# A change to a kernel

A Trainium2 kernel in raw Bass. Each change is traced through the code before it is run; then its result is given, and at the end why.

## The inputs

From the reference program:

~~~python
kernel_name = 'mk_decoder_preln_d1_seqx_r4_de9f5f'
~~~

The reference program's inputs, by name, type and shape:

~~~text
x: float32 [16, 128, 256]
ctx_512: float32 [16, 128, 128]
L0_attn_Wq: float32 [8, 16, 256, 64]
L0_attn_bq: float32 [8, 16, 64]
L0_attn_Wk: float32 [8, 16, 256, 64]
L0_attn_bk: float32 [8, 16, 64]
L0_attn_Wv: float32 [8, 16, 256, 64]
L0_attn_bv: float32 [8, 16, 64]
L0_attn_Wo: float32 [8, 1024, 256]
L0_attn_bo: float32 [8, 256]
L0_attn_ln1_s: float32 [8, 256]
L0_attn_ln1_b: float32 [8, 256]
L0_attn_W1: float32 [8, 256, 1024]
L0_attn_b1: float32 [8, 1024]
L0_attn_W2: float32 [8, 1024, 256]
L0_attn_b2: float32 [8, 256]
L0_attn_ln2_s: float32 [8, 256]
L0_attn_ln2_b: float32 [8, 256]
L0_xattn_Wq: float32 [256, 256]
L0_xattn_bq: float32 [256]
L0_xattn_Wk: float32 [128, 256]
L0_xattn_bk: float32 [256]
L0_xattn_Wv: float32 [128, 256]
L0_xattn_bv: float32 [256]
L0_xattn_Wo: float32 [256, 256]
L0_xattn_bo: float32 [256]
L0_ffn_gate_w: float32 [8, 256]
L0_ffn_shared_gate: float32 [512, 256]
L0_ffn_shared_up: float32 [512, 256]
L0_ffn_shared_down: float32 [256, 512]
L0_ffn_r_gate: float32 [8, 512, 256]
L0_ffn_r_up: float32 [8, 512, 256]
L0_ffn_r_down: float32 [8, 256, 512]
~~~

## The kernel

This version passes the check below. Parts that the changes do not touch are left out, as marked.

~~~python
from contextlib import ExitStack
import concourse.bass as bass
from concourse import mybir
F32 = mybir.dt.float32
F32R = mybir.dt.float32r
U32 = mybir.dt.uint32
I32 = mybir.dt.int32
ALU = mybir.AluOpType
ACT = mybir.ActivationFunctionType
AX = mybir.AxisListType
P = 128
SEQS, SEQ, D = 16, 128, 256
KD = D // P
LAYERS, HEADS, HK, F = 8, 16, 64, 1024
HC = F // P
TS = 4
# ... lines 17 to 25 left out
def bcast(ap, n):
    return ap.unsqueeze(1).to_broadcast([ap.shape[0], n, ap.shape[1]])
# ... lines 28 to 34 left out
def attention_stack(nc, X, ident, x, Wq, bq, Wk, bk, Wv, bv, Wo, bo, s1, c1, W1, b1, W2, b2, s2, c2):
    with ExitStack() as ctx:
        def sb(name, shape, dt=F32):
            return ctx.enter_context(nc.sbuf_tensor(name, shape, dt))
        def sem(name):
            return ctx.enter_context(nc.semaphore(name))
        WHI = sb("WHI", [P, HC, 3, KD, P], F32R)
        WLO = sb("WLO", [P, HC, 3, KD, P], F32R)
# ... lines 43 to 48 left out
        BNEG = sb("BNEG", [P, 3, HC])
# ... lines 50 to 85 left out
        x_in = [sem(f"x_in{k}") for k in range(2)]
        staged = [sem(f"staged{s}") for s in range(RING)]
        ba_in = [sem(f"ba_in{h}") for h in range(2)]
        bo_in, b1_in, b2_in, wo_in, w2_in, ln1_in, ln2_in = (
            sem(n) for n in ("bo_in", "b1_in", "b2_in", "wo_in", "w2_in", "ln1_in", "ln2_in"))
        k_mm, v_mm, q_mm, y_mm, yt_mm, x1t_mm, h_mm, z_mm, zt_mm, xt_mm = (
            sem(n) for n in ("k_mm", "v_mm", "q_mm", "y_mm", "yt_mm", "x1t_mm", "h_mm", "z_mm", "zt_mm", "xt_mm"))
        b_neg, clipped, ex, log, inv, y_act, x1_hi, h_act, z_act, xt_hi = (
            sem(n) for n in ("b_neg", "clipped", "ex", "log", "inv", "y_act", "x1_hi", "h_act", "z_act", "xt_hi"))
        snap, kf, wq, kv_mul, sums, stat, denom, residue, recip, xt_lo, x1_lo = (
            sem(n) for n in ("snap", "kf", "wq", "kv_mul", "sums", "stat", "denom", "residue", "recip", "xt_lo", "x1_lo"))
        res1, mv1, x0, n1, res2, mv2, n2, mv0 = (
            sem(n) for n in ("res1", "mv1", "x0", "n1", "res2", "mv2", "n2", "mv0"))
        half_set, w_hi, w_lo, r1, r2, xn_s, xn, r0 = (
            sem(n) for n in ("half_set", "w_hi", "w_lo", "r1", "r2", "xn_s", "xn", "r0"))
        att, att_s, x1, x1_s = (sem(n) for n in ("att", "att_s", "x1", "x1_s"))
# ... lines 102 to 110 left out
        def _(sp):
# ... lines 112 to 134 left out
            def load_ln(dst, scale, bias, layer, done):
                sp.dma_start(dst[:, 0, :], scale[bass.ds(layer, 1), :].to_broadcast([P, D])).then_inc(done, 16)
                sp.dma_start(dst[:, 1, :], bias[bass.ds(layer, 1), :].to_broadcast([P, D])).then_inc(done, 16)
# ... lines 138 to 166 left out
            for t in range(TILES):
                sp.dma_start(X[:, t * TS:(t + 1) * TS, :],
                             x[t * TS:(t + 1) * TS, :, :].rearrange("b s d -> s b d")).then_inc(x_in[min(t, 1)], 16)
# ... lines 170 to 190 left out
        def _(pool):
            def split_piece(layer, k, first):
                s = k % RING
                pool.wait_ge(staged[s], staged_value(layer, k))
                if k < HC:
                    hi, lo = (w[:, k, :, :, :].rearrange("p m c n -> p (m c n)") for w in (WHI, WLO))
                    if not first:
                        pool.wait_ge(v_mm, layer * TILES * HC + (k + 1 - HC))
                    src = STAGE[:, s, :]
                else:
                    m = 2 * (k - HC)
                    hi, lo = (w[:, m:m + 2, :, :].rearrange("p m c n -> p (m c n)") for w in (W1HI, W1LO))
# ... lines 203 to 205 left out
                nc.gpsimd.tensor_tensor(hi, src, ONE[:, :].to_broadcast(src.shape), ALU.mult).then_inc(w_hi, 1)
                pool.wait_ge(w_hi, layer * PIECES + (k + 1))
                nc.gpsimd.tensor_tensor(lo, src, hi.bitcast(F32), ALU.subtract).then_inc(w_lo, 1)
            def rstd(out, var, eps, var_sem, var_value, done, value):
                pool.wait_ge(var_sem, var_value)
                nc.gpsimd.tensor_tensor(out, var, eps[:, 0:out.shape[1]], ALU.add).then_inc(done, 1)
# ... lines 212 to 218 left out
            def normed_input(l, t):
# ... lines 220 to 225 left out
                nc.gpsimd.tensor_tensor(r, r, bcast(LN2P[:, 0, :], TS), ALU.mult).then_inc(xn_s, 1)
                pool.wait_ge(xn_s, g + 1)
                nc.gpsimd.tensor_tensor(X[:, t * TS:(t + 1) * TS, :], r, bcast(LN2P[:, 1, :], TS),
                                        ALU.add).then_inc(xn, 1)
            def slot(l, t, load=False):
                g = l * TILES + t
                tile, more = exists(l, t) and at_least(l, t, 0), exists(l, t + 1)
# ... lines 233 to 242 left out
                if tile:
# ... lines 244 to 248 left out
                    nc.gpsimd.tensor_tensor(r, r, bcast(LN1P[:, 0, :], TS), ALU.mult).then_inc(x1_s, 1)
                    pool.wait_ge(x1_s, g + 1)
                    nc.gpsimd.tensor_tensor(r, r, bcast(LN1P[:, 1, :], TS), ALU.add).then_inc(x1, 1)
# ... lines 252 to 254 left out
            for k in range(HC):
                if k % 2 == 0:
                    t = k // 2
                    bs = slice(t * TS, (t + 1) * TS)
# ... lines 259 to 270 left out
        def _(pe):
# ... lines 272 to 329 left out
            def slot(l, t):
# ... lines 331 to 334 left out
                tile, more = exists(l, t) and at_least(l, t, 0), exists(l, t + 1)
# ... lines 336 to 403 left out
        def _(act):
            def clip_keys(l, t, p):
# ... lines 406 to 417 left out
                for i in range(2):
                    act.wait_ge(k_mm, 2 * n + i + 1)
                    nc.scalar.activation(EX[:, b, 2 + i, :], PS[:, KB + i, :], ACT.Relu, scale=-1.0,
                                         bias=BNEG[:, 0, 2 * p + i:2 * p + i + 1])
            def clip_queries(l, t, p):
                n, b = (l * TILES + t) * PAIRS + p, p % 2
                for i in range(2):
                    act.wait_ge(q_mm, 2 * n + i + 1)
                    ins = nc.scalar.activation(EX[:, b, 4 + i, :], PS[:, QB + i, :], ACT.Relu, scale=-1.0,
                                               bias=BNEG[:, 2, 2 * p + i:2 * p + i + 1])
# ... lines 428 to 455 left out
            def input_hi(j):
                act.wait_ge(xt_mm, j + 1)
                nc.scalar.copy(XTHI[:, :, :], PS[:, KB:KB + 2, :]).then_inc(xt_hi, 1)
# ... lines 459 to 465 left out
            def hidden(l, t, g, between):
                if t == 0:
                    act.wait_ge(b1_in, (l + 1) * 16)
                for m in range(HC):
                    act.wait_ge(h_mm, g * HC + (m + 1))
                    nc.scalar.activation(H[:, m, :], PS[:, QB + m % 4, :], ACT.Gelu_apprx_tanh,
                                         bias=B1[:, m:m + 1]).then_inc(h_act, 1)
                    if between is not None:
                        weigh(*between, (m,))
            def slot(l, t):
# ... lines 476 to 478 left out
                tile, more = exists(l, t) and at_least(l, t, 0), exists(l, t + 1)
# ... lines 480 to 505 left out
                if tile:
                    act.wait_ge(x1t_mm, g + 1)
                    nc.scalar.copy(X1HI[:, :, :], PS[:, KB:KB + 2, :]).then_inc(x1_hi, 1)
# ... lines 509 to 513 left out
                if tile:
                    hidden(tl, tt, g, (nl, nt, 2) if more else None)
                elif more:
# ... lines 517 to 522 left out
            with act.Fori(0, LAYERS - 1, 1) as l:
# ... lines 524 to 528 left out
        def _(dve):
            def by_seq(ap):
                return ap.rearrange("p c (b s) -> p (c b) s", b=TS)
            def features(l, t, p):
                n, b = (l * TILES + t) * PAIRS + p, p % 2
                dve.wait_ge(ex, n + 1)
                nc.vector.tensor_scalar(EX[:, b, 2:6, :], EX[:, b, 2:6, :], -1.0, 1.0, ALU.add, ALU.add).then_inc(snap, 1)
# ... lines 536 to 538 left out
                for i in range(2):
                    c = 2 * p + i
                    nc.vector.scalar_tensor_tensor(EX[:, b, 2 + i, :], PS[:, KB + i, :], BUP[:, 0, c:c + 1],
                                                   EX[:, b, 2 + i, :], ALU.add, ALU.max).then_inc(kf, 1)
                for i in range(2):
                    c = 2 * p + i
                    nc.vector.scalar_tensor_tensor(EX[:, b, 4 + i, :], PS[:, QB + i, :], BUP[:, 2, c:c + 1],
                                                   EX[:, b, 4 + i, :], ALU.add, ALU.max).then_inc(wq, 1)
            def sums_of(l, t, p, normed1=None):
                n, b = (l * TILES + t) * PAIRS + p, p % 2
                for i in range(2):
                    c = 2 * p + i
                    dve.wait_ge(v_mm, 2 * n + i + 1)
                    dve.wait_ge(kf, 2 * n + i + 1)
                    nc.vector.scalar_tensor_tensor(EX[:, b, i, :], PS[:, VB + i, :], BA[:, 1, c:c + 1],
                                                   EX[:, b, 2 + i, :], ALU.add, ALU.mult).then_inc(kv_mul, 1)
                if normed1 is not None:
                    normed(*normed1)
                dve.wait_ge(kv_mul, 2 * n + 2)
                nc.vector.tensor_reduce(SUMS[:, b, :], by_seq(EX[:, b, 0:4, :]), AX.X, ALU.add).then_inc(sums, 1)
            def denominators(l, t, p):
# ... lines 560 to 562 left out
                nc.vector.tensor_scalar(sumk, sumk, TINY, 1.0 / EPS_ATT, ALU.max, ALU.mult).then_inc(stat, 1)
# ... lines 564 to 568 left out
                nc.vector.tensor_tensor(q, q, spread(ES[:, b, :], SEQ), ALU.add).then_inc(denom, 1)
                if at_least(l, t, 1) or p > 1:
                    dve.wait_ge(att, n - 1)
                nc.vector.scalar_tensor_tensor(CC[:, b, :], kvs, 1.0 / EPS_ATT, ES[:, b, :], ALU.mult,
                                               ALU.mult).then_inc(stat, 1)
                dve.wait_ge(stat, n * 4 + 3)
                nc.vector.tensor_tensor(CE[:, b, :], CC[:, b, :], ES[:, b, :], ALU.mult).then_inc(stat, 1)
            def newton(l, t, p):
                n, b = (l * TILES + t) * PAIRS + p, p % 2
                dve.wait_ge(inv, n + 1)
                nc.vector.tensor_tensor(EX[:, b, 4:6, :], EX[:, b, 4:6, :], INV[:, b, :, :], ALU.mult).then_inc(residue, 1)
                dve.wait_ge(residue, n + 1)
                nc.vector.scalar_tensor_tensor(INV[:, b, :, :], EX[:, b, 4:6, :], 2.0, INV[:, b, :, :], ALU.subtract,
                                               ALU.mult).then_inc(recip, 1)
            def input_lo(j):
                dve.wait_ge(xt_hi, j + 1)
                nc.vector.tensor_tensor(XTLO[:, :, :], PS[:, KB:KB + 2, :], XTHI[:, :, :].bitcast(F32),
                                        ALU.subtract).then_inc(xt_lo, 1)
            def hidden_lo(g):
                dve.wait_ge(x1_hi, g + 1)
                nc.vector.tensor_tensor(X1LO[:, :, :], PS[:, KB:KB + 2, :], X1HI[:, :, :].bitcast(F32),
                                        ALU.subtract).then_inc(x1_lo, 1)
            def residual(w, value, mm, add, res):
                dve.wait_ge(mm, value)
                nc.vector.tensor_tensor(R[:, w, :, :], Ytm[:, :, :], add, ALU.add).then_inc(res, 1)
# ... lines 594 to 603 left out
            def normed(w, value, means, rstds, done, i):
                dve.wait_ge(rstds, 2 * value)
                dve.wait_ge(means, 2 * value)
                for b in range(TS):
                    ins = nc.vector.tensor_scalar(R[:, w, b, :], R[:, w, b, :], MV[:, i, b, 0:1], RSTD[:, i, b:b + 1],
                                                  ALU.subtract, ALU.mult)
                ins.then_inc(done, 1)
            def slot(l, t):
# ... lines 612 to 614 left out
                tile, more = exists(l, t) and at_least(l, t, 0), exists(l, t + 1)
# ... lines 616 to 624 left out
                if more:
# ... lines 626 to 636 left out
                if more:
# ... lines 638 to 641 left out
                if more:
# ... lines 643 to 656 left out
            def norm_input(t):
                dve.wait_ge(r0, 2 * t + 2)
                dve.wait_ge(mv0, 2 * t + 2)
                for b in range(t * TS, (t + 1) * TS):
                    ins = nc.vector.tensor_scalar(X[:, b, :], X[:, b, :], MV0[:, b, 0:1], RSTD0[:, b:b + 1],
                                                  ALU.subtract, ALU.mult)
                ins.then_inc(x0, 1)
            def input_statistics(t):
                if t < 2:
                    dve.wait_ge(x_in[t], 16 if t == 0 else 16 * (TILES - 1))
# ... lines 667 to 684 left out
            with dve.Fori(0, LAYERS - 1, 1) as l:
# ... lines 686 to 689 left out
XH, XK = 16, 16
CH = P // XK
CTX = 128
# ... lines 693 to 696 left out
class FeedForward:
    def __init__(self, nc, ctx):
        def sb(name, shape):
            return ctx.enter_context(nc.sbuf_tensor(name, shape, F32))
# ... lines 701 to 706 left out
        self.rows_in = nc.dram_tensor("rows_in", (ROWS, D), F32, kind="Internal").ap()
        self.rows_out = nc.dram_tensor("rows_out", (ROWS, D), F32, kind="Internal").ap()
        self.shared_in, self.routed_in, self.zero_set, self.zeroed = (
            ctx.enter_context(nc.semaphore(n)) for n in ("shared_in", "routed_in", "zero_set", "zeroed"))
def cross_attention(nc, X, ident, ffn, a, x, ctx_in, Wq, bq, Wk, bk, Wv, bv, Wo, bo):
    with ExitStack() as ctx:
        def sb(name, shape, dt=F32):
            return ctx.enter_context(nc.sbuf_tensor(name, shape, dt))
# ... lines 715 to 721 stand in the diff
        WOX = sb("XWO", [P, KD, D])
        BQ = sb("XBQ", [P, KD])
# ... lines 724 to 741 stand in the diff
        ET = sb("XET", [P, 2, CH, SEQ])
        RD = sb("XRD", [P, 2, CH])
        O = sb("XO", [P, 2, D])
        OT = sb("XOT", [P, 2, KD, P])
        S = ctx.enter_context(nc.psum_tensor("XS", [P, 2, CH * SEQ], F32))
        PT = ctx.enter_context(nc.psum_tensor("XPT", [P, CH * SEQ], F32))
        A = ctx.enter_context(nc.psum_tensor("XA", [P, 512], F32))
# ... lines 749 to 769 stand in the diff
            sp.dma_start(WOX[:, :, :], Wo.rearrange("(c p) n -> p c n", p=P)).then_inc(w_in, 16)
            load_inputs(1)
            sp.dma_start(BQ[:, :], bq.rearrange("(c p) -> p c", p=P), allow_slow_non_contiguous=True).then_inc(bias_in, 16)
            sp.dma_start(BK[:, :], bk.rearrange("(c p) -> p c", p=P), allow_slow_non_contiguous=True).then_inc(bias_in, 16)
            sp.dma_start(BV[:, :], bv.unsqueeze(0).to_broadcast([P, D])).then_inc(bias_in, 16)
            sp.dma_start(BOX[:, :], bo.unsqueeze(0).to_broadcast([P, D])).then_inc(bias_in, 16)
            def rows(w):
                return w.rearrange("(c p) n -> p c n", p=P)
            sp.dma_start(ffn.GT[:, :, :], rows(a["L0_ffn_gate_w"]), allow_slow_non_contiguous=True
                         ).then_inc(ffn.shared_in, 16)
            for m, n in enumerate(("gate", "up")):
                sp.dma_start(ffn.SGU[:, m, :, :], rows(a["L0_ffn_shared_" + n])).then_inc(ffn.shared_in, 16)
            sp.dma_start(ffn.SD[:, :, :], rows(a["L0_ffn_shared_down"])).then_inc(ffn.shared_in, 16)
            sp.wait_ge(ffn.zero_set, 1)
            sp.dma_start(ffn.rows_in[:, :].rearrange("(u p) d -> p u d", p=P), bcast(ffn.ZERO[:, :], RT)
                         ).then_inc(ffn.zeroed, 16)
            for e in range(a["L0_ffn_r_gate"].shape[0]):
# ... lines 787 to 804 stand in the diff
                nc.gpsimd.tensor_scalar(RSTD[:, bs], MV[:, bs, 1], 1e-5, None, ALU.add).then_inc(v0, 1)
# ... lines 806 to 827 stand in the diff
            return b, not (known and b == 0), not (known and b >= SEQS - 1), not (known and b >= SEQS - 2)
        def steps(engine, run):
            for j in range(2):
                run(0, j)
            with engine.Fori(1, SEQS // 2 - 1, 1) as i:
                for j in range(2):
                    run(i, j)
            for j in range(2):
                run(SEQS // 2 - 1, j)
        @block.tensor
        def _(pe):
            def turn_inputs(b, j):
                pe.wait_ge(z, b + 1)
# ... lines 841 to 849 stand in the diff
                                           start=True, stop=True)
                for c in range(KD):
                    for kc in range(KD):
                        ins = nc.tensor.matmul(A[:, c * P:(c + 1) * P], WQ[:, kc, c * P:(c + 1) * P], ZT[:, j, kc, :],
# ... lines 854 to 871 stand in the diff
                pe.wait_ge(e, u + 1)
                if not (type(b) is int and u < 1):
                    pe.wait_ge(et, u)
                for h in range(CH):
                    ins = nc.tensor.transpose(PT[:, h * SEQ:(h + 1) * SEQ], E[:, c, h, :], ident[:, :])
                ins.then_inc(pt_mm, 1)
            def weigh(b, j, c):
# ... lines 879 to 881 left out
                if not (type(b) is int and u < 1):
                    pe.wait_ge(o, u)
                for h in range(CH):
                    ins = nc.tensor.matmul(B[:, h * (XK + 1):(h + 1) * (XK + 1)], ET[:, c, h, :], V1[:, j, c * CH + h, :],
                                           start=True, stop=True)
                ins.then_inc(pv_mm, 1)
            def turn_output(b, j, outputs):
                pe.wait_ge(o, outputs)
                for kc in range(KD):
                    ins = nc.tensor.transpose(B[:, 256 + kc * P:256 + (kc + 1) * P], O[:, j, kc * P:(kc + 1) * P],
                                              ident[:, :])
                ins.then_inc(ot_mm, 1)
            def project(b, j):
                pe.wait_ge(ot, b + 1)
                for kc in range(KD):
                    ins = nc.tensor.matmul(B[:, 256:512], OT[:, j, kc, :], WOX[:, kc, :], start=(kc == 0),
                                           stop=(kc == KD - 1))
                ins.then_inc(p_mm, 1)
# ... lines 900 to 928 stand in the diff
            steps(pe, run)
            turn_output(SEQS - 1, 1, SEQS * KD)
            project(SEQS - 1, 1)
        @block.scalar
# ... lines 933 to 948 stand in the diff
                nc.scalar.activation(E[:, c, :, :], E[:, c, :, :], ACT.Exp, scale=XK ** -0.5).then_inc(e, 1)
            def turned_weights(b, c):
                act.wait_ge(pt_mm, b * KD + (c + 1))
                nc.scalar.copy(ET[:, c, :, :], PT[:, :].rearrange("p (h s) -> p h s", h=CH)).then_inc(et, 1)
            def turned_output(b, j):
                act.wait_ge(ot_mm, b + 1)
                nc.scalar.copy(OT[:, j, :, :], B[:, 256:512].rearrange("p (c t) -> p c t", c=KD)).then_inc(ot, 1)
# ... lines 956 to 964 stand in the diff
                    turned_output(b - 1, k)
                if after:
                    weights(b + 1, 0)
                if after2:
                    inputs(b + 2, j)
            act.wait_ge(bias_in, 64)
            inputs(0, 0)
            qk(0, 0)
            inputs(1, 1)
            weights(0, 0)
            steps(act, run)
            turned_output(SEQS - 1, 1)
        @block.vector
        def _(dve):
# ... lines 979 to 987 stand in the diff
                                        BV[:, :].rearrange("p (h k) -> p h k", h=XH), ALU.add).then_inc(v1, 1)
            def shifted(b, c):
                u = b * KD + c
                dve.wait_ge(s_mm, u + 1)
                scores = S[:, c, :].rearrange("p (h s) -> p h s", h=CH)
                nc.vector.tensor_reduce(MX[:, c, :], scores, AX.X, ALU.max).then_inc(mx, 1)
                dve.wait_ge(mx, u + 1)
                nc.vector.tensor_tensor(E[:, c, :, :], scores, spread(MX[:, c, :], SEQ), ALU.subtract).then_inc(sh, 1)
            def output(b, j, c):
                u = b * KD + c
                dve.wait_ge(pv_mm, u + 1)
                out = B[:, 0:CH * (XK + 1)].rearrange("p (h k) -> p h k", h=CH)
                nc.vector.reciprocal(RD[:, c, :], out[:, :, XK]).then_inc(rd, 1)
                dve.wait_ge(rd, u + 1)
                nc.vector.tensor_tensor(O[:, j, c * P:(c + 1) * P].rearrange("p (h k) -> p h k", h=CH),
                                        out[:, :, 0:XK], spread(RD[:, c, :], XK), ALU.mult).then_inc(o, 1)
            def update(b):
                dve.wait_ge(p_mm, b + 1)
                dve.wait_ge(ob, b + 1)
                nc.vector.tensor_tensor(X[:, b, :], X[:, b, :], B[:, 256:512], ALU.add).then_inc(upd, 1)
            def run(i, j):
# ... lines 1009 to 1014 stand in the diff
                    values(b + 1, k)
                if after2:
                    normed(b + 2, j)
                if before:
                    update(b - 1)
                if after:
                    shifted(b + 1, 0)
# ... lines 1022 to 1028 stand in the diff
                    ins = nc.vector.bn_stats(ST[:, b, :], X[:, b, :])
                ins.then_inc(prep, 1)
                dve.wait_ge(prep, 3 * k + 2)
                for b in range(bs.start, bs.stop):
                    ins = nc.vector.bn_aggr(MV[:, b, :], ST[:, b, :])
                ins.then_inc(prep, 1)
            prepare(0)
            dve.wait_ge(r0, 1)
            dve.wait_ge(prep, 3)
            normed(0, 0)
# ... lines 1039 to 1044 stand in the diff
            dve.wait_ge(prep, 6)
            steps(dve, run)
            update(SEQS - 1)
def mixture(nc, X, ident, out, ffn):
    with ExitStack() as ctx:
        EID = ctx.enter_context(nc.sbuf_tensor("EID", [P, RT], I32))
        ROW = ctx.enter_context(nc.sbuf_tensor("ROW", [P, SEQS], U32))
        PSX = ctx.enter_context(nc.psum_tensor("PSX", [P, 8, 512], F32))
        route(nc, X, ident, ffn, EID, ROW, PSX)
        experts(nc, ident, ffn, EID, PSX)
        combine(nc, X, ffn.rows_out, ROW, out)
def route(nc, X, ident, ffn, EID, ROW, PSX):
    with ExitStack() as ctx:
        def sb(name, shape, dt=F32):
            return ctx.enter_context(nc.sbuf_tensor(name, shape, dt))
        def sem(name):
            return ctx.enter_context(nc.semaphore(name))
# ... lines 1062 to 1091 left out
        consts, before_set, v0, r0, xs, scattered = (
            sem(n) for n in ("rconsts", "before_set", "rv0", "rr0", "rxs", "scattered"))
        zt_mm, lg_mm, pre_mm, g_mm, u_mm, o_mm = (
            sem(n) for n in ("rzt_mm", "lg_mm", "pre_mm", "rg_mm", "ru_mm", "ro_mm"))
        zg, sc, sg = (sem(n) for n in ("zg", "sc", "rsg"))
        prep, zn, step, oh, row, mxl, hs, upd = (
            sem(n) for n in ("rprep", "rzn", "rstep", "roh", "rrow", "rmxl", "rhs", "rupd"))
        block = ctx.enter_context(nc.Block())
        @block.gpsimd
        def _(pool):
# ... lines 1102 to 1105 left out
            nc.gpsimd.iota(IOTE[:, :, :], pattern=[[0, SEQS], [1, E]], base=0, channel_multiplier=0,
                           allow_small_or_imprecise_dtypes=True)
            nc.gpsimd.iota(IOT128[:, :, :], pattern=[[0, E], [P, SEQS]], base=0, channel_multiplier=0,
                           allow_small_or_imprecise_dtypes=True)
            nc.gpsimd.iota(IOTU[:, :, :], pattern=[[1, RT], [0, E]], base=0, channel_multiplier=0,
# ... lines 1111 to 1113 left out
            nc.gpsimd.affine_select(out=BEFORE[:, :], in_=BEFORE[:, :], compare_op=ALU.is_ge, fill=0.0, base=-1,
                                    pattern=[[1, P]], channel_multiplier=-1).then_inc(before_set, 1)
            pool.wait_ge(prep, 2)
            nc.gpsimd.tensor_scalar(RSTD[:, :], MV[:, :, 1], 1e-5, None, ALU.add).then_inc(v0, 1)
            pool.wait_ge(v0, 1)
            nc.gpsimd.tensor_tensor(RSTD[:, :], RSTD[:, :], HALF[:, :], ALU.pow).then_inc(r0, 1)
            pool.wait_ge(sc, 1)
            pool.wait_ge(zt_mm, TILES)
            for b in range(SEQS):
                ins = nc.gpsimd.tensor_tensor(ZN[:, b, :], ZN[:, b, :], SC[:, b:b + 1].to_broadcast([P, D]), ALU.mult)
# ... lines 1124 to 1127 left out
            for b in range(SEQS):
                pool.indirect_dma_start(out=ffn.rows_in[:, :], out_offset=bass.IndirectOffsetOnAxis(ROW[:, b:b + 1], 0),
# ... lines 1130 to 1132 left out
        def _(pe):
            def turn_rows(q):
# ... lines 1135 to 1137 left out
                for kc in range(KD):
                    for b in range(TS):
                        ins = nc.tensor.transpose(PSX[:, 2 + 2 * (q % 2) + kc, b * P:(b + 1) * P],
                                                  ZN[:, q * TS + b, kc * P:(kc + 1) * P], ident[:, :])
                ins.then_inc(zt_mm, 1)
            def logits(q):
                pe.wait_ge(zg, q + 1)
                for b in range(TS):
                    s = q * TS + b
                    for kc in range(KD):
                        ins = nc.tensor.matmul(PSX[:, 6, s * E:(s + 1) * E], ZG[:, q, kc, b * P:(b + 1) * P],
                                               GT[:, kc, :], start=(kc == 0), stop=(kc == KD - 1))
                return ins
            def gate_up(q, c):
                n = q * FC + c
                for m, (done, read) in enumerate(((g_mm, sg), (u_mm, hs))):
                    if n >= 2:
                        pe.wait_ge(read, n - 1)
                    for kc in range(KD):
                        ins = nc.tensor.matmul(PSX[:, 2 + 2 * (c % 2) + m, :], SGU[:, m, kc, c * P:(c + 1) * P],
                                               ZG[:, q, kc, :], start=(kc == 0), stop=(kc == KD - 1))
# ... lines 1159 to 1194 left out
        def _(act):
            for q in range(TILES):
                act.wait_ge(zt_mm, q + 1)
                nc.scalar.copy(ZG[:, q, :, :], PSX[:, 2 + 2 * (q % 2):4 + 2 * (q % 2), :]).then_inc(zg, 1)
# ... lines 1199 to 1207 left out
        def _(dve):
# ... lines 1209 to 1215 left out
            dve.wait_ge(r0, 1)
            dve.wait_ge(prep, 2)
            for q in range(TILES):
                for b in range(q * TS, (q + 1) * TS):
                    ins = nc.vector.tensor_scalar(ZN[:, b, :], X[:, b, :], MV[:, b, 0:1], RSTD[:, b:b + 1], ALU.subtract,
                                                  ALU.mult)
# ... lines 1222 to 1233 left out
            then(nc.vector.scalar_tensor_tensor(PICK[:, :, :], PICK[:, :, :], float(E), IOTE[:, :, :], ALU.mult, ALU.add))
# ... lines 1235 to 1238 left out
            for b in range(SEQS):
                then(nc.vector.tensor_tensor(BASE[:, b + 1, :], BASE[:, b, :], TOTS[:, b, :], ALU.add))
            then(nc.vector.tensor_tensor(MORE[:, :, :], spread(BASE[:, SEQS, :], SEQS), IOT128[:, :, :], ALU.is_gt))
            then(nc.vector.tensor_reduce(NT[:, :], MORE[:, :, :], AX.X, ALU.add))
            for e in range(E):
                then(nc.vector.tensor_tensor(START[:, e + 1:e + 2], START[:, e:e + 1], NT[:, e:e + 1], ALU.add))
            then(nc.vector.tensor_tensor(PAST[:, :, :], bcast(START[:, 1:E + 1], RT), IOTU[:, :, :], ALU.is_le))
            then(nc.vector.tensor_reduce(EIDF[:, :], PAST[:, :, :], AX.X, ALU.add))
            then(nc.vector.tensor_scalar(EID[:, :], EIDF[:, :], float(E - 1), None, ALU.min))
            then(nc.vector.tensor_scalar(RB[:, :], START[:, 0:E], float(P), None, ALU.mult))
            then(nc.vector.tensor_tensor(POS[:, :, :], BASE[:, 0:SEQS, :], bcast(RB[:, :], SEQS), ALU.add))
            then(nc.vector.tensor_tensor(POS[:, :, :], POS[:, :, :], PSX[:, 7, 0:P].rearrange("p (b e) -> p b e", e=E),
                                         ALU.add))
            dve.wait_ge(oh, 1)
            then(nc.vector.tensor_tensor(POS[:, :, :], POS[:, :, :], OH[:, :, :], ALU.mult))
            then(nc.vector.tensor_reduce(POSF[:, :], POS[:, :, :], AX.X, ALU.add))
            nc.vector.tensor_copy(ROW[:, :], POSF[:, :]).then_inc(row, 1)
            def gated(q, c):
# ... lines 1257 to 1261 left out
                nc.vector.tensor_tensor(HS[:, c, :], SGS[:, c % 2, :], PSX[:, 3 + 2 * (c % 2), :],
                                        ALU.mult).then_inc(hs, 1)
            def added(q):
                dve.wait_ge(o_mm, q + 1)
                for b in range(2):
                    x2 = X[:, q * TS + 2 * b:q * TS + 2 * b + 2, :]
                    ins = nc.vector.tensor_tensor(x2, x2, PSX[:, b, :].rearrange("p (s d) -> p s d", s=2), ALU.add)
# ... lines 1269 to 1275 left out
def experts(nc, ident, ffn, EID, PSX):
    with ExitStack() as ctx:
        def sb(name, shape, dt=F32):
            return ctx.enter_context(nc.sbuf_tensor(name, shape, dt))
        def sem(name):
            return ctx.enter_context(nc.semaphore(name))
# ... lines 1282 to 1288 left out
        xu_in = [sem(f"xu_in{j}") for j in range(2)]
        stored = [sem(f"stored{j}") for j in range(2)]
        xt_mm, g_mm, u_mm, at_mm, o_mm = (sem(n) for n in ("uxt_mm", "g_mm", "u_mm", "at_mm", "o_mm"))
        xt, sg, ac, at, ou = (sem(n) for n in ("uxt", "sg", "ac", "at", "ou"))
# ... lines 1293 to 1295 left out
        def _(sp):
            def load(i, j):
                u = 2 * i + j
                if not (type(i) is int and i == 0):
                    sp.wait_ge(xt_mm, u - 1)
                sp.dma_start(XU[:, j, :], ffn.rows_in[bass.ds(u * P, P), :]).then_inc(xu_in[j], 16)
            for j in range(2):
                load(0, j)
            with sp.Fori(1, PAIRS, 1) as i:
# ... lines 1305 to 1308 left out
        def _(pool):
            def store(i, j):
                u = 2 * i + j
                pool.wait_ge(ou, u + 1)
                pool.dma_start(ffn.rows_out[bass.ds(u * P, P), :], OU[:, j, :]).then_inc(stored[j], 16)
            with pool.Fori(0, PAIRS, 1) as i:
# ... lines 1315 to 1320 left out
        def _(pe):
            def turn_input(i, j):
                u = 2 * i + j
                pe.wait_ge(xu_in[j], 16 * i + 16)
                if not (type(i) is int and u == 0):
                    pe.wait_ge(xt, u)
                for kc in range(KD):
                    ins = nc.tensor.transpose(PSX[:, 6, kc * P:(kc + 1) * P], XU[:, j, kc * P:(kc + 1) * P], ident[:, :])
                ins.then_inc(xt_mm, 1)
            def gate_up(i, j):
                u = 2 * i + j
                e = nc.tensor.value_load(EID[0:1, bass.ds(u, 1)], min_val=0, max_val=E - 1)
                pe.wait_ge(xt, u + 1)
                for m, done in enumerate((g_mm, u_mm)):
                    if not (type(i) is int and i == 0):
                        pe.wait_ge((sg, ac)[m], u - 1)
                    for kc in range(KD):
                        ins = nc.tensor.matmul(PSX[:, 2 * m + j, :], XTU[:, j, kc, :], WGU[:, e, m, kc, :],
                                               start=(kc == 0), stop=(kc == KD - 1))
                    ins.then_inc(done, 1)
            def turn_hidden(i, j):
                u = 2 * i + j
                pe.wait_ge(ac, u + 1)
                if not (type(i) is int and u == 0):
                    pe.wait_ge(at, u)
                for c in range(FC):
                    ins = nc.tensor.transpose(PSX[:, 4, c * P:(c + 1) * P], AC[:, j, c * P:(c + 1) * P], ident[:, :])
                ins.then_inc(at_mm, 1)
            def down(i, j):
                u = 2 * i + j
                e = nc.tensor.value_load(EID[0:1, bass.ds(u, 1)], min_val=0, max_val=E - 1)
                pe.wait_ge(at, u + 1)
                if not (type(i) is int and i == 0):
# ... lines 1354 to 1358 left out
            def pair(i, more):
# ... lines 1360 to 1365 left out
                if more:
# ... lines 1367 to 1373 left out
            with pe.Fori(1, PAIRS - 1, 1) as i:
# ... lines 1375 to 1379 left out
        def _(act):
            def evac_input(i, j):
                act.wait_ge(xt_mm, 2 * i + (j + 1))
                nc.scalar.copy(XTU[:, j, :, :], PSX[:, 6, 0:D].rearrange("p (c t) -> p c t", c=KD)).then_inc(xt, 1)
# ... lines 1384 to 1387 left out
            def evac_hidden(i, j):
                act.wait_ge(at_mm, 2 * i + (j + 1))
                nc.scalar.copy(AT[:, j, :, :], PSX[:, 4, :].rearrange("p (c t) -> p c t", c=FC)).then_inc(at, 1)
            def pair(i, more):
# ... lines 1392 to 1396 left out
                if more:
# ... lines 1398 to 1401 left out
            with act.Fori(0, PAIRS - 1, 1) as i:
# ... lines 1403 to 1406 left out
        def _(dve):
            def product(i, j):
# ... lines 1409 to 1411 left out
                nc.vector.tensor_tensor(AC[:, j, :], SG[:, j, :], PSX[:, 2 + j, :], ALU.mult).then_inc(ac, 1)
# ... lines 1413 to 1425 left out
            with dve.Fori(1, PAIRS, 1) as i:
                pair(i, False)
            result(PAIRS, 0, False)
def combine(nc, X, rows_out, ROW, out):
    with ExitStack() as ctx:
        def sem(name):
            return ctx.enter_context(nc.semaphore(name))
        RO = ctx.enter_context(nc.sbuf_tensor("RO", [P, SEQS, D], F32))
        ro_in = [sem(f"ro_in{h}") for h in range(2)]
        ready, written = sem("ready"), sem("written")
# ... lines 1436 to 1444 left out
        def _(pool):
            for b in range(SEQS):
                pool.indirect_dma_start(out=RO[:, b, :], out_offset=None, in_=rows_out[:, :],
                                        in_offset=bass.IndirectOffsetOnAxis(ROW[:, b:b + 1], 0)
                                        ).then_inc(ro_in[b // (SEQS // 2)], 16)
        @block.vector
        def _(dve):
            for t in range(TILES):
                bs = slice(t * TS, (t + 1) * TS)
                dve.wait_ge(ro_in[t // 2], 16 * SEQS // 2)
                nc.vector.tensor_tensor(X[:, bs, :], X[:, bs, :], RO[:, bs, :], ALU.add).then_inc(ready, 1)
def decoder(nc, a, out):
    with ExitStack() as ctx:
        X = ctx.enter_context(nc.sbuf_tensor("X", [P, SEQS, D], F32))
        ident = ctx.enter_context(nc.sbuf_tensor("ident", [P, P], F32))
        ident_set = ctx.enter_context(nc.semaphore("ident_set"))
        with nc.Block() as block:
            @block.gpsimd
            def _(pool):
                nc.gpsimd.memset(ident[:, :], 0.0).then_inc(ident_set, 1)
                pool.wait_ge(ident_set, 1)
                nc.gpsimd.affine_select(out=ident[:, :], in_=ident[:, :], compare_op=ALU.not_equal, fill=1.0, base=0,
                                        pattern=[[-1, P]], channel_multiplier=1).then_inc(ident_set, 1)
                pool.wait_ge(ident_set, 2)
        attention_stack(nc, X, ident, a["x"], *(a["L0_attn_" + n] for n in (
            "Wq", "bq", "Wk", "bk", "Wv", "bv", "Wo", "bo", "ln1_s", "ln1_b", "W1", "b1", "W2", "b2", "ln2_s", "ln2_b")))
        with ExitStack() as late:
            ffn = FeedForward(nc, late)
            cross_attention(nc, X, ident, ffn, a, a["x"], a["ctx_512"], *(a["L0_xattn_" + n] for n in (
                "Wq", "bq", "Wk", "bk", "Wv", "bv", "Wo", "bo")))
            mixture(nc, X, ident, out, ffn)
def kernel(**inputs):
    import numpy as np
    from concourse import bacc
    from concourse.bass_utils import run_bass_kernel_spmd
# ... lines 1480 to 1485 stand in the diff
    decoder(nc, aps, out)
    return run_bass_kernel_spmd(nc, [arrays], core_ids=[0]).results[0]["out"]
~~~

## The check

Each version is built for the chip and then run in the instruction-level simulator with its race detector on. The run must end, and the outputs must be finite and agree with the reference within bounds. A version can fail by a data race, a semaphore race, a deadlock, NaN or inf, wrong values, a read of memory that it has not written, or a refusal by the build. The simulator fills memory that was never written with NaN and refuses most reads of bytes that still belong to an earlier tile.

## Change 1, to the kernel above

~~~diff
--- before.py
+++ after.py
@@ -715,7 +715,6 @@
         def sem(name):
             return ctx.enter_context(nc.semaphore(name))
         XIN = sb("XIN", [P, SEQS, D])
-        CTXS = sb("CTXS", [P, SEQS, CTX])
         WQ = sb("XWQ", [P, KD, D])
         WK = sb("XWK", [P, D])
         WV = sb("XWV", [P, D])
@@ -724,18 +723,17 @@
         BK = sb("XBK", [P, KD])
         BV = sb("XBV", [P, D])
         BOX = sb("XBO", [P, D])
-        MASK = sb("XMASK", [P, CH, SEQ])
         HALF = sb("XHALF", [P, SEQS])
         ST = sb("XST", [P, SEQS, 6])
         MV = sb("XMV", [P, SEQS, 2])
         RSTD = sb("XRSTD", [P, SEQS])
         Z = sb("XZ", [P, 2, D])
-        CSEQ = sb("XCSEQ", [P, 2, CTX])
         ZT = sb("XZT", [P, 2, KD, P])
         CT = sb("XCT", [P, 2, P])
-        QT = sb("XQT", [P, 2, KD, P])
-        KT = sb("XKT", [P, 2, KD, P])
-        KX = sb("XKX", [P, 2, CH, SEQ])
+        QHI = sb("XQHI", [P, 2, KD, P], F32R)
+        QLO = sb("XQLO", [P, 2, KD, P], F32R)
+        KT = sb("XKT", [P, 2, KD, P], F32R)
+        KX = sb("XKX", [P, KD, 2, CH, SEQ], F32R)
         V1 = sb("XV1", [P, 2, XH, XK + 1])
         MX = sb("XMX", [P, 2, CH])
         E = sb("XE", [P, 2, CH, SEQ])
@@ -749,21 +747,38 @@
         B = ctx.enter_context(nc.psum_tensor("XB", [P, 512], F32))
         PARTS = (slice(0, TS), slice(TS, SEQS))
         x_in = [sem(f"xx_in{k}") for k in range(2)]
+        ct_in = [sem(f"xct_in{j}") for j in range(2)]
         w_in, bias_in = (sem(n) for n in ("xw_in", "xbias_in"))
-        set0, ones_set, v0, r0, mask_set, kx = (sem(n) for n in ("xset0", "xones_set", "xv0", "xr0", "xmask_set", "xkx"))
+        set0, ones_set, v0, r0, kx_zero = (sem(n) for n in ("xset0", "xones_set", "xv0", "xr0", "xkx_zero"))
+        kx = [sem(f"xkx{c}") for c in range(KD)]
+        k_lo, q_lo = sem("xk_lo"), sem("xq_lo")
         prep, z, mx, sh, rd, o, v1, ob, upd = (
             sem(n) for n in ("xprep", "xz", "xmx", "xsh", "xrd", "xo", "xv1", "xob", "xupd"))
         zct_mm, qk_mm, v_mm, s_mm, pt_mm, pv_mm, ot_mm, p_mm = (
             sem(n) for n in ("xzct_mm", "xqk_mm", "xv_mm", "xs_mm", "xpt_mm", "xpv_mm", "xot_mm", "xp_mm"))
         zct, qt, kt, e, et, ot = (sem(n) for n in ("xzct", "xqt", "xkt", "xe", "xet", "xot"))
         block = ctx.enter_context(nc.Block())
+        def apart(queue, i, j, c):
+            b = 2 * i + j
+            queue.wait_ge(k_lo, b + 1)
+            if not (type(i) is int and b == 0):
+                queue.wait_ge(s_mm, b * KD + c - 1)
+            for h in range(CH):
+                rows = slice(h * XK, (h + 1) * XK)
+                queue.dma_start(KX[rows, c, :, h, :].bitcast(F32), KT[rows, :, c, :].bitcast(F32)).then_inc(kx[c], 16)
         @block.sync
         def _(sp):
             def load_inputs(k):
                 bs = PARTS[k]
                 sp.dma_start(XIN[:, bs, :], x[bs, :, :].rearrange("b s d -> s b d")).then_inc(x_in[k], 16)
-                sp.dma_start(CTXS[:, bs, :], ctx_in[bs, :, :].rearrange("b s d -> s b d")).then_inc(x_in[k], 16)
+            def load_ctx(i, j):
+                b = 2 * i + j
+                if not (type(i) is int and i == 0):
+                    sp.wait_ge(v_mm, b - 1)
+                sp.dma_start(CT[:, j, :], ctx_in[bass.ds(b, 1), :, :].rearrange("b d s -> d (b s)")).then_inc(ct_in[j], 16)
             load_inputs(0)
+            load_ctx(0, 0)
+            load_ctx(0, 1)
             sp.dma_start(WQ[:, :, :], Wq.rearrange("(c p) n -> p c n", p=P)).then_inc(w_in, 16)
             sp.dma_start(WK[:, :], Wk).then_inc(w_in, 16)
             sp.dma_start(WV[:, :], Wv).then_inc(w_in, 16)
@@ -787,18 +802,25 @@
                 for m, n in enumerate(("gate", "up")):
                     sp.dma_start(ffn.WGU[:, e, m, :, :], rows(a["L0_ffn_r_" + n][e, :, :])).then_inc(ffn.routed_in, 16)
                 sp.dma_start(ffn.WD[:, e, :, :], rows(a["L0_ffn_r_down"][e, :, :])).then_inc(ffn.routed_in, 16)
+            sp.wait_ge(kx_zero, 1)
+            def sequence(i, j, more):
+                apart(sp, i, j, 0)
+                if more:
+                    load_ctx(i + 1, j)
+            for j in range(2):
+                sequence(0, j, True)
+            with sp.Fori(1, SEQS // 2 - 1, 1) as i:
+                for j in range(2):
+                    sequence(i, j, True)
+            for j in range(2):
+                sequence(SEQS // 2 - 1, j, False)
         @block.gpsimd
         def _(pool):
             nc.gpsimd.memset(ffn.ZERO[:, :], 0.0).then_inc(ffn.zero_set, 1)
             nc.gpsimd.memset(HALF[:, :], -0.5).then_inc(set0, 1)
-            nc.gpsimd.memset(MASK[:, :, :], 1.0).then_inc(set0, 1)
             nc.gpsimd.memset(V1[:, :, :, XK:XK + 1], 1.0).then_inc(ones_set, 1)
-            pool.wait_ge(set0, 2)
-            nc.gpsimd.affine_select(out=MASK[:, :, :], in_=MASK[:, :, :], compare_op=ALU.is_ge, fill=0.0, base=0,
-                                    pattern=[[-XK, CH], [0, SEQ]], channel_multiplier=1).then_inc(mask_set, 1)
-            pool.wait_ge(mask_set, 1)
-            nc.gpsimd.affine_select(out=MASK[:, :, :], in_=MASK[:, :, :], compare_op=ALU.is_ge, fill=0.0, base=XK - 1,
-                                    pattern=[[XK, CH], [0, SEQ]], channel_multiplier=-1).then_inc(mask_set, 1)
+            nc.gpsimd.memset(KX[:, :, :, :, :].bitcast(F32), 0.0).then_inc(kx_zero, 1)
+            pool.wait_ge(set0, 1)
             def rstd(k):
                 bs = PARTS[k]
                 pool.wait_ge(prep, 3 * k + 3)
@@ -806,22 +828,13 @@
                 pool.wait_ge(v0, k + 1)
                 nc.gpsimd.tensor_tensor(RSTD[:, bs], RSTD[:, bs], HALF[:, bs], ALU.pow).then_inc(r0, 1)
             rstd(0)
-            pool.wait_ge(mask_set, 2)
-            def apart(i, j, c):
-                u = (2 * i + j) * KD + c
-                pool.wait_ge(kt, 2 * i + (j + 1))
-                if not (type(i) is int and u < 2):
-                    pool.wait_ge(s_mm, u - 1)
-                nc.gpsimd.tensor_tensor(KX[:, c, :, :], bcast(KT[:, j, c, :], CH), MASK[:, :, :], ALU.mult).then_inc(kx, 1)
-            apart(0, 0, 0)
-            apart(0, 0, 1)
             rstd(1)
-            apart(0, 1, 0)
-            apart(0, 1, 1)
+            pool.wait_ge(kx_zero, 1)
+            for j in range(2):
+                apart(pool, 0, j, 1)
             with pool.Fori(1, SEQS // 2, 1) as i:
                 for j in range(2):
-                    for c in range(KD):
-                        apart(i, j, c)
+                    apart(pool, i, j, 1)
         def step(i, j):
             b = 2 * i + j
             known = type(i) is int
@@ -841,9 +854,10 @@
                 if not (type(b) is int and b == 0):
                     pe.wait_ge(v1, b)
                 for kc in range(KD):
-                    nc.tensor.transpose(A[:, kc * P:(kc + 1) * P], Z[:, j, kc * P:(kc + 1) * P], ident[:, :])
-                nc.tensor.transpose(A[:, 2 * P:3 * P], CSEQ[:, j, :], ident[:, :]).then_inc(zct_mm, 1)
-            def make_qk(b, j):
+                    ins = nc.tensor.transpose(A[:, kc * P:(kc + 1) * P], Z[:, j, kc * P:(kc + 1) * P], ident[:, :])
+                ins.then_inc(zct_mm, 1)
+            def make_qk(b, j, i):
+                pe.wait_ge(ct_in[j], 16 * i + 16)
                 pe.wait_ge(zct, b + 1)
                 for c in range(KD):
                     ins = nc.tensor.matmul(A[:, (2 + c) * P:(3 + c) * P], WK[:, c * P:(c + 1) * P], CT[:, j, :],
@@ -854,18 +868,20 @@
                                                start=(kc == 0), stop=(kc == KD - 1))
                 ins.then_inc(qk_mm, 1)
             def make_v(b, j):
-                pe.wait_ge(qt, b + 1)
-                pe.wait_ge(kt, b + 1)
+                pe.wait_ge(q_lo, b + 1)
                 nc.tensor.matmul(A[:, 0:D], CT[:, j, :], WV[:, :], start=True, stop=True).then_inc(v_mm, 1)
             def scores(b, j, c):
                 u = b * KD + c
-                pe.wait_ge(kx, u + 1)
+                pe.wait_ge(kx[c], (b + 1) * 16 * CH)
+                pe.wait_ge(q_lo, b + 1)
                 if not (type(b) is int and u < 2):
                     pe.wait_ge(sh, u - 1)
                 for hf in range(2):
-                    ins = nc.tensor.matmul(S[:, c, hf * 512:(hf + 1) * 512], QT[:, j, c, :],
-                                           KX[:, c, hf * 4:(hf + 1) * 4, :].rearrange("p h s -> p (h s)"),
-                                           start=True, stop=True)
+                    out = S[:, c, hf * 512:(hf + 1) * 512]
+                    hi, lo = (KX[:, c, part, hf * 4:(hf + 1) * 4, :].rearrange("p h s -> p (h s)") for part in range(2))
+                    nc.tensor.matmul(out, QHI[:, j, c, :], hi, start=True, stop=False)
+                    nc.tensor.matmul(out, QHI[:, j, c, :], lo, start=False, stop=False)
+                    ins = nc.tensor.matmul(out, QLO[:, j, c, :], hi, start=False, stop=True)
                 ins.then_inc(s_mm, 1)
             def turn_weights(b, j, c):
                 u = b * KD + c
@@ -900,29 +916,29 @@
             def run(i, j):
                 b, before, after, after2 = step(i, j)
                 k = 1 - j
+                if after:
+                    make_qk(b + 1, k, i + j)
                 scores(b, j, 1)
                 turn_weights(b, j, 0)
-                if after:
-                    make_qk(b + 1, k)
                 weigh(b, j, 0)
                 if after:
                     make_v(b + 1, k)
                 turn_weights(b, j, 1)
                 if before:
                     turn_output(b - 1, k, b * KD + 1)
-                if after:
-                    scores(b + 1, k, 0)
                 if before:
                     project(b - 1, k)
                 if after2:
                     turn_inputs(b + 2, j)
+                if after:
+                    scores(b + 1, k, 0)
                 if before:
                     pe.wait_ge(upd, b)
                 weigh(b, j, 1)
             pe.wait_ge(w_in, 64)
             pe.wait_ge(ones_set, 1)
             turn_inputs(0, 0)
-            make_qk(0, 0)
+            make_qk(0, 0, 0)
             make_v(0, 0)
             turn_inputs(1, 1)
             scores(0, 0, 0)
@@ -933,16 +949,18 @@
         def _(act):
             def inputs(b, j):
                 act.wait_ge(zct_mm, b + 1)
-                nc.scalar.copy(ZT[:, j, :, :], A[:, 0:2 * P].rearrange("p (c t) -> p c t", c=KD))
-                nc.scalar.copy(CT[:, j, :], A[:, 2 * P:3 * P]).then_inc(zct, 1)
+                nc.scalar.copy(ZT[:, j, :, :], A[:, 0:2 * P].rearrange("p (c t) -> p c t", c=KD)).then_inc(zct, 1)
             def qk(b, j):
                 act.wait_ge(qk_mm, b + 1)
+                if not (type(b) is int and b == 0):
+                    for c in range(KD):
+                        act.wait_ge(kx[c], b * 16 * CH)
                 for c in range(KD):
-                    ins = nc.scalar.activation(KT[:, j, c, :], A[:, (2 + c) * P:(3 + c) * P], ACT.Identity,
+                    ins = nc.scalar.activation(KT[:, 0, c, :], A[:, (2 + c) * P:(3 + c) * P], ACT.Identity,
                                                bias=BK[:, c:c + 1])
                 ins.then_inc(kt, 1)
                 for c in range(KD):
-                    ins = nc.scalar.activation(QT[:, j, c, :], A[:, c * P:(c + 1) * P], ACT.Identity, bias=BQ[:, c:c + 1])
+                    ins = nc.scalar.activation(QHI[:, j, c, :], A[:, c * P:(c + 1) * P], ACT.Identity, bias=BQ[:, c:c + 1])
                 ins.then_inc(qt, 1)
             def weights(b, c):
                 act.wait_ge(sh, b * KD + (c + 1))
@@ -956,9 +974,9 @@
             def run(i, j):
                 b, before, after, after2 = step(i, j)
                 k = 1 - j
-                turned_weights(b, 0)
                 if after:
                     qk(b + 1, k)
+                turned_weights(b, 0)
                 weights(b, 1)
                 turned_weights(b, 1)
                 if before:
@@ -979,9 +997,20 @@
             def normed(b, j):
                 if not (type(b) is int and b < 2):
                     dve.wait_ge(zct_mm, b - 1)
-                nc.vector.tensor_copy(CSEQ[:, j, :], CTXS[:, b, :])
                 nc.vector.tensor_scalar(Z[:, j, :], X[:, b, :], MV[:, b, 0:1], RSTD[:, bass.ds(b, 1)], ALU.subtract,
                                         ALU.mult).then_inc(z, 1)
+            def residues(b, j):
+                for c in range(KD):
+                    if c == 0:
+                        dve.wait_ge(kt, b + 1)
+                    ins = nc.vector.scalar_tensor_tensor(KT[:, 1, c, :], A[:, (2 + c) * P:(3 + c) * P], BK[:, c:c + 1],
+                                                         KT[:, 0, c, :].bitcast(F32), ALU.add, ALU.subtract)
+                ins.then_inc(k_lo, 1)
+                dve.wait_ge(qt, b + 1)
+                for c in range(KD):
+                    ins = nc.vector.scalar_tensor_tensor(QLO[:, j, c, :], A[:, c * P:(c + 1) * P], BQ[:, c:c + 1],
+                                                         QHI[:, j, c, :].bitcast(F32), ALU.add, ALU.subtract)
+                ins.then_inc(q_lo, 1)
             def values(b, j):
                 dve.wait_ge(v_mm, b + 1)
                 nc.vector.tensor_tensor(V1[:, j, :, 0:XK], A[:, 0:D].rearrange("p (h k) -> p h k", h=XH),
@@ -1009,6 +1038,8 @@
                 b, before, after, after2 = step(i, j)
                 k = 1 - j
                 nc.vector.tensor_tensor(X[:, b, :], X[:, b, :], BOX[:, :], ALU.add).then_inc(ob, 1)
+                if after:
+                    residues(b + 1, k)
                 shifted(b, 1)
                 output(b, j, 0)
                 if after:
@@ -1022,7 +1053,7 @@
                 output(b, j, 1)
             def prepare(k):
                 bs = PARTS[k]
-                dve.wait_ge(x_in[k], 32)
+                dve.wait_ge(x_in[k], 16)
                 nc.vector.tensor_tensor(X[:, bs, :], X[:, bs, :], XIN[:, bs, :], ALU.add).then_inc(prep, 1)
                 dve.wait_ge(prep, 3 * k + 1)
                 for b in range(bs.start, bs.stop):
@@ -1039,6 +1070,7 @@
             normed(1, 1)
             prepare(1)
             dve.wait_ge(bias_in, 64)
+            residues(0, 0)
             values(0, 0)
             shifted(0, 0)
             dve.wait_ge(r0, 2)
@@ -1480,6 +1512,7 @@
     nc = bacc.Bacc("TRN2", target_bir_lowering=False, num_devices=1)
     arrays = {name: np.ascontiguousarray(np.swapaxes(a, -1, -2) if name.startswith("L0_ffn_") else a)
               for name, a in inputs.items()}
+    arrays["ctx_512"] = np.ascontiguousarray(np.swapaxes(arrays["ctx_512"], 1, 2))
     aps = {name: nc.dram_tensor(name, a.shape, mybir.dt.from_np(a.dtype), kind="ExternalInput").ap()
            for name, a in arrays.items()}
     out = nc.dram_tensor("out", (SEQS, SEQ, D), F32, kind="ExternalOutput").ap()
~~~

### Trace

1. Hunks in order.
- Allocations: `CTXS`, `MASK`, `CSEQ`, `QT` go. `QHI`, `QLO` [P,2,KD,P], `KT` [P,2,KD,P] (dim 1 now hi/lo) and `KX` [P,KD,2,CH,SEQ] become F32R.
- Semaphores: new `ct_in[j]`, `kx_zero`, `kx[c]`, `k_lo`, `q_lo`; `mask_set` goes.
- `apart`: 8 SBUF to SBUF DMAs `KT` to `KX` per (b, c), each +16 on `kx[c]`.
- SP: `load_ctx` into `CT[:, j, :]`; a loop of `apart(sp, i, j, 0)` and `load_ctx(i + 1, j)`.
- Pool: memset of `KX`; mask building removed; `apart(pool, i, j, 1)`.
- PE: no ctx transpose; `make_qk` waits `ct_in`; `make_v` waits `q_lo`; `scores` has three float32r matmuls per bank of `S`; `run` reordered.
- ACT: `qk` waits `kx[c]`, writes `KT[:, 0]` and `QHI`, and moves ahead of `turned_weights(b, 0)`.
- DVE: new `residues` reads `A`, writes `KT[:, 1]`, `QLO`; `x_in` wait 32 to 16.
- Host: ctx transposed.

2. `x_in`, `set0`. One DMA per part remains, so 16 is the full count. `set0` has one increment left (`HALF`) and the wait is 1. The removed `mask_set` waits guarded only `MASK`.

3. `CT`. The source `"b d s -> d (b s)"` is [CTX=128, SEQ=128], matching the old transposed layout, and `CT` is F32 like `WK` and `WV`. `make_qk(b + 1, k, i + j)`: for j=0, b+1=2i+1 is pair i; for j=1, b+1=2i+2 is pair i+1. For b+1=15 the wait is `ct_in[1] >= 16*7+16 = 128`, and slot 1 gets 8 loads. Overwrite: `load_ctx(1, 0)` is b=2 and waits `v_mm >= 1`, the last reader of `CT[:, 0]`. The next load on the same semaphore therefore follows consumption of the earlier one.

4. `KX` writers and readers. `KX[rows, c, :, h, :]` and `KT[rows, :, c, :]` are both [16, 2, 128]. Both queues wait `kx_zero` before their first `apart`, so off-diagonal blocks are 0. `scores(b, c)` waits `kx[c] >= (b+1)*128`, which is 8 × 16 per sequence. Can the next batch fill that count early? The batch for b+1 needs `k_lo >= b+2`, which needs `kt`, and `qk(b+1)` waits `kx[c] >= (b+1)*128` for both c. Batches on one semaphore never overlap. Overwrite: `s_mm >= b*KD + c - 1`. For b=1: c=0 gives 1 (`scores(0,0)`), c=1 gives 2 (`scores(0,1)`). For b=15: 29 and 30, which are `scores(14,0)` and `scores(14,1)`. These are the last readers.

5. `KT` single buffer. `qk(b)` overwrites `KT[:, 0]` after both `kx[c]` reach b*128, so the DMA reads of b-1 are done. `residues(b)` writes `KT[:, 1]` after `kt >= b+1`, which inherits that. DVE's earlier read of `KT[:, 0]` ended before `k_lo >= b`, which those DMAs waited for.

6. `QHI`/`QLO` slot k, written for b+1, last read by `scores(b-1, 1)`. `qk(b+1)` waits `qk_mm >= b+2`. `make_qk(b+1)` stands in `run(b)`, after `scores(b-1,1)` in `run(b-1)`. The Trainium skill, "PSUM — Partial Sum Buffer", states that matmuls start and complete in program order, which orders the overwrite. `scores` waits `q_lo >= b+1`, itself behind `qt`.

7. `S`. Shape [P, 2, 1024] fp32: each `hf` slice is 512 columns, one whole bank. The group start/continue/stop runs to its end before the next `hf`, and no other group shares the bank. Both operands of each matmul are F32R. The `sh >= u-1` wait is unchanged. hi·hi + hi·lo + lo·hi omits only lo·lo.

8. Deadlock over the reorder? Prologue: PE `make_v(0)` needs `q_lo >= 1` from `residues(0,0)`, which needs ACT `qk(0,0)`, which needs only `qk_mm`. PE `turn_inputs(1)` waits `v1 >= 1` from `values(0,0)`, next on DVE. In `run(0)`: PE `make_qk(1)` needs `zct >= 2` (ACT prologue `inputs(1,1)`); `scores(0,1)` needs Pool's `apart(0,0,1)`, behind `rstd(1)` and `prepare(1)`, which DVE runs before `residues(0,0)`. ACT `qk(1)` needs `kx` at 128 and then releases `residues(1)`, then `shifted(0,1)`. `scores(b+1,0)` needs SP's `apart`, behind `load_ctx` waiting `v_mm >= b+1`, already met. `turn_inputs(b+2)` waits `z` and `v1`, which DVE gives after `weigh(b, j, 0)` and `make_v(b+1)`, both earlier on PE. No cycle appears.

9. PE writes to bank `A` against readers. `make_qk(b+1)` waits `zct >= b+2`. That follows `turn_inputs(b+1)`, which waited `v1 >= b+1`, so `values(b)` is done. `make_v(b)` waits `q_lo >= b+1`, the last DVE read, which follows `qt` and so every ACT read. The `k_lo` reads of columns 256:512 are earlier DVE instructions and are next overwritten only by `make_qk(b+1)`, behind `v1`.

10. Two readers of bank `A`. `A` is [P, 512] fp32, 2 KiB, one bank, on all 128 partitions. Run b=0. ACT issues four activations: K c=0 (columns 256:384), K c=1 (384:512) with `then_inc(kt, 1)`, then Q c=0 (0:128) and Q c=1 (128:256) with `then_inc(qt, 1)`. DVE `residues(0,0)` does `dve.wait_ge(kt, b + 1)` and then reads `A[:, (2 + c) * P:(3 + c) * P]` for c=0, 1. Its `dve.wait_ge(qt, b + 1)` comes only after those two reads. Does anything order the two DVE K reads against the two ACT Q reads? ACT waits on nothing between `kt` and the Q activations, and never on `k_lo`. DVE has waited only `kt`. Both pairs are released by the same event, the end of the second K activation. The same PSUM page states that two engines on one bank and quadrant raise a collision error, ScalarE read against VectorE read included, and at disjoint columns too. In the old code the only DVE read of `A` was `values`, behind `v_mm`, which was behind `qt` and `kt`. The new pair is unordered for every b from 0 to 15.

11. Operand legality. Each `residues` instruction has one PSUM input, an SBUF pointer scalar and one SBUF tensor, all from partition 0. The `KX` DMAs use `.bitcast(F32)` on both sides, so no cast is asked of SP's queue; the Trainium skill, "DMA: Bandwidth & Descriptors", says a float32r destination always casts, which the bitcast avoids. `KX` is then written under an F32 view by memset and DMA and read as F32R by PE. The Trainium skill does not say whether a build accepts that, so it stays an open risk.

12. Space. Removed: `CTXS` 8 KiB, `MASK` 4, `CSEQ` 1, `QT` 2, old `KX` 8, total 23 KiB. Added: `QHI` and `QLO` 4, `KX` 16, total 20 KiB. Usage falls by 3 KiB.

13. Weighing. Counts, slots and waits close, and no cycle shows. The one fault the printed lines establish is step 10: DVE's K reads in `residues` and ACT's Q activations in `qk` touch bank `A` with no order, first at b=0 in the prologue, on every schedule. A build refusal over the F32 view of `KX` would come earlier but rests on unknown builder behaviour. The forecast is a PSUM bank conflict on `A`.

Verdict before the run: it fails with a data race (chance of passing: 22 in 100).

### Result

The version failed with a data race.

~~~text
PsumBankConflict: PSUM bank conflict (core 0): DVE READ(XA) and the earlier Activation READ(XA) both use PSUM bank 6, partitions 0-31, and nothing orders them: the earlier instruction is Activation instruction #2405 and engine DVE is only synchronized with Activation instructions through #2403.
Prior Instruction I-7386 : ACT Activation out=[dt.float32r@XQHI_set+128:[[512, 128], [1, 128]]] in=[dt.float32@XA_set+128:[[512, 128], [1, 128]], dt.float32@XBQ_set+1:[[2, 128], [1, 1]], 1, 0] func=ActivationFunctionType.Identity  update:S[xqt]++1
Current Instruction I-7581 : DVE TensorScalarPtr wait:S[xkt]>=1 out=[dt.float32r@XKT_set+256:[[512, 128], [1, 128]]] in=[dt.float32@XA_set+256:[[512, 128], [1, 128]], dt.float32@XBK_set:[[2, 128], [1, 1]], dt.float32@XKT_set:[[512, 128], [1, 128]]] op0=AluOpType.add reverse0=False op1=AluOpType.subtract reverse1=False apply_transpose=False is_tensor_scalar_addr=False is_scalar_tensor_tensor=True is_tensor_tensor_scan=False negate_second_output=False 
~~~

## Trying a fix

Step 10 found this fault. The prior instruction, I-7386, is the ACT `QHI` activation at `XA_set+128`, Q with c=1. The current one, I-7581, is the first `residues` read at `XA_set+256`, released by `S[xkt]>=1`. DVE is synchronized only through #2403, short of #2405. The `qt` wait must precede both K reads.

~~~diff
--- before.py
+++ after.py
@@ -1004,8 +1004,8 @@
                     if c == 0:
                         dve.wait_ge(kt, b + 1)
+                        dve.wait_ge(qt, b + 1)
                     ins = nc.vector.scalar_tensor_tensor(KT[:, 1, c, :], A[:, (2 + c) * P:(3 + c) * P], BK[:, c:c + 1],
                                                          KT[:, 0, c, :].bitcast(F32), ALU.add, ALU.subtract)
                 ins.then_inc(k_lo, 1)
-                dve.wait_ge(qt, b + 1)
                 for c in range(KD):
                     ins = nc.vector.scalar_tensor_tensor(QLO[:, j, c, :], A[:, c * P:(c + 1) * P], BQ[:, c:c + 1],
~~~

Both ACT Q reads now end before the first DVE read of `A`. ACT's next read of that bank is `inputs(b+1)`, behind `zct_mm`, hence behind `v1` and every earlier DVE read. The Q activations never wait on `residues`, so the moved wait adds no cycle, and no count or space changes. The remaining risk is a fault this one hid, in the `KX` transfers or in the float32r products' accuracy. A pass is likely. Chance of passing: 80 in 100.

The patched version passed the check.

The pass bears out the order cure: with both waits ahead of the K reads, the check reports no conflict on `A` and no second fault; the patched version was not run on a chip. The patch cures the fault. It gives up the overlap of VectorE's K reads with ScalarE's Q activations, which was the fault itself. The float32r scores and the `KX` transfers stay. The try's sentence that the Q activations never wait on `residues` holds only within one b: from b=1 on, `qk(b)` waits `kx[c]`, whose DMAs wait for the `k_lo` of `residues(b-1)`. That is an earlier sequence, so the moved wait still adds no cycle.

## Why change 1 failed

The rule comes from the Trainium skill, "PSUM — Partial Sum Buffer": two engines may not access one bank and 32-partition quadrant together, read against read and disjoint columns included. Before the change the only VectorE read of `A` was `values`, behind `v_mm`, and `make_v` waited on `qt` and `kt`.

A chip would likely be harmed too (not run): the page reports status 1004 and wrong read data when such accesses overlap.

The trace in hindsight. Step 10 decided it and holds. Its phrase that one event releases both pairs is loose: `kt` releases only the VectorE reads, and the Q activations wait on nothing further. Recounts agree: `ct_in[1] >= 128`, `s_mm` 29 and 30 at b=15, and 23 KiB removed against 20 KiB added.

Step 11's open doubt concerned `KX` written through `.bitcast(F32)` and read as F32R. The failing version had already got through the build, and the patched version passed the check with those lines unchanged. The pass also agrees with steps 4 to 9, which found the counts, the slots and the waits closed.

To carry over. When a change adds an access to a PSUM bank that another engine also uses, check that it is ordered, before or after, against each of that engine's accesses to the same bank and quadrant, not only against the instruction whose output it consumes. Disjoint columns and read against read do not exempt the pair.
